# A change to a kernel

A Trainium2 kernel in raw Bass. Each change is traced through the code before it is run; then its result is given, and at the end why.

## The inputs

The reference program's inputs, by name, type and shape:

~~~text
L0_attn_x: float32 [2, 512, 256]
L0_attn_w_qkv: float32 [768, 256]
L0_attn_w_out: float32 [256, 256]
L0_ffn_Wg: float32 [16, 256]
L0_ffn_W1: float32 [16, 176, 256]
L0_ffn_W3: float32 [16, 176, 256]
L0_ffn_W2: float32 [16, 256, 176]
L0_ffn_Ws1: float32 [352, 256]
L0_ffn_Ws3: float32 [352, 256]
L0_ffn_Ws2: float32 [256, 352]
L0_c: float32 [2, 256]
L0_wmod: float32 [256, 1536]
L1_attn_Wq: float32 [256, 256]
L1_attn_bq: float32 [256]
L1_attn_Wk: float32 [16, 256]
L1_attn_bk: float32 [16]
L1_attn_Wv: float32 [16, 256]
L1_attn_bv: float32 [16]
L1_attn_Wo: float32 [256, 256]
L1_attn_bo: float32 [256]
L1_ffn_w12: float32 [8, 256, 256]
L1_ffn_w3: float32 [8, 256, 128]
L1_ffn_router_w: float32 [8, 256]
L1_ffn_expert_bias: float32 [8]
L1_ffn_sw1: float32 [1024, 256]
L1_ffn_sw2: float32 [1024, 256]
L1_ffn_sw3: float32 [256, 1024]
L1_c: float32 [2, 256]
L1_wmod: float32 [256, 1536]
~~~

## The kernel

This version passes the check below. Parts that the changes do not touch are left out, as marked.

~~~python
from contextlib import ExitStack
import numpy as np
import concourse.bass as bass
from concourse import mybir
F32 = mybir.dt.float32
F32R = mybir.dt.float32r
I32 = mybir.dt.int32
ACT = mybir.ActivationFunctionType
ALU = mybir.AluOpType
X = mybir.AxisListType.X
P = 128
B, S, D = 2, 512, 256
KC = D // P
NT = S // P
H, DH = 16, 16
# ... lines 16 to 28 stand in the diff
TILES = [-(-(EXPERTS[l] * INTER[l] + SHARED[l]) // P) for l in range(2)]
TW = 2 * D + D
SELK = 64
SELW = TW + P
ONES_ROW = 48
RSQRT_MAGIC = float(0x5F3759DF)
def build(nc, io, out):
    ctx = ExitStack()
    with ctx:
        def sb(name, shape, dt=F32):
            return ctx.enter_context(nc.sbuf_tensor(name, shape, dt))
# ... lines 40 to 54 stand in the diff
        ct = sb("ct", [P, 2, KC, B])
        sc = sb("sc", [P, 2, KC, B])
# ... lines 57 to 63 left out
        wqkv = [sb(f"wqkv_{n}", [P, KC, 3 * D], F32R) for n in ("hi", "lo")]
        wout = [[sb(f"wout{l}_{n}", [P, KC, D], F32R) for n in ("hi", "lo")] for l in range(2)]
        wq1 = [sb(f"wq1_{n}", [P, KC, D], F32R) for n in ("hi", "lo")]
# ... lines 67 to 80 left out
        hF = sb("hF", [P, KC, B, S])
# ... lines 82 to 100 stand in the diff
        ez = sb("ez", [P, NT, 16])
# ... lines 102 to 107 left out
        cparts = sb("cparts", [P, B, NT, SELK])
        cT = sb("cT", [SELK, B, S], F32R)
        fw = [sb(f"fw_raw{s}", [P, SELW]) for s in range(2)]
        fwR = [[sb(f"fw{s}_{n}", [P, TW], F32R) for n in ("hi", "lo")] for s in range(2)]
# ... lines 112 to 120 stand in the diff
        consts = sem("consts")
        split = sem("split")
        pool_order = sem("pool_order")
        dve_order = sem("dve_order")
        act_order = sem("act_order")
        sc_done = sem("sc_done")
        scb_done = sem("scb_done")
        mod_ps = sem("mod_ps")
        modT_taken = sem("modT_taken")
        gate_taken = sem("gate_taken")
        xn_ready = sem("xn_ready")
        xt_ready = sem("xt_ready")
        h_ready = sem("h_ready")
        hi_ready = sem("hi_ready")
        hl_ready = sem("hl_ready")
        proj = sem("proj")
        qhi = sem("qhi")
        qlo = sem("qlo")
# ... lines 139 to 145 stand in the diff
        oT_hi = sem("oT_hi")
        oT_lo = sem("oT_lo")
        y_ps = sem("y_ps")
        x_new = sem("x_new")
        lg_ps = sem("lg_ps")
        z_ready = sem("z_ready")
        ez_ready = sem("ez_ready")
        cp_ready = sem("cp_ready")
        cT_ps = sem("cT_ps")
        cT_ready = sem("cT_ready")
        out_written = sem("out_written")
# ... lines 157 to 170 stand in the diff
                sp.dma_start(dst, src).then_inc(loaded[name], 16)
            load("ct", ct[:, :, :, :], io["ct"])
            load("x0", x[:, 0, :, :], io["x"][0:S, :].rearrange("(t p) d -> p t d", p=P))
# ... lines 174 to 188 left out
            load("ebias", ebias[:, :], io["ebias"].partition_broadcast(P))
# ... lines 190 to 221 stand in the diff
                sp.dma_start(fw[s][:, :], io[f"ffn{l}"][bass.ds(i, 1), :, :].rearrange("a p n -> (a p) n"))\
                    .then_inc(ff[l][f"w{s}"], 16)
            def load_ffn_all(l):
                for s in range(2):
                    load_ffn(l, 0, s, s)
                with sp.Fori(1, TILES[l] // 2) as p:
                    for s in range(2):
                        load_ffn(l, p, s, 2 * p + s)
                if TILES[l] % 2:
# ... lines 231 to 267 stand in the diff
                sp.dma_start(out[b * S:(b + 1) * S, :].rearrange("(t p) d -> p t d", p=P), x[:, b, :, :])\
                    .then_inc(out_written, 16)
            sp.wait_ge(out_written, 16 * B)
        @block.gpsimd
        def _(pool):
            order = [0]
            def then(ins):
                order[0] += 1
                ins.then_inc(pool_order, 1)
                pool.wait_ge(pool_order, order[0])
# ... lines 278 to 299 stand in the diff
                if not (isinstance(p, int) and p == 0):
                    pool.wait_ge(f["w2"], 2 * (2 * p + s - 1))
                nc.gpsimd.tensor_tensor(fsel[s][:, :], fw[s][0:SELK, TW:SELW], zeroR[0:SELK, :].bitcast(F32), ALU.add)
                nc.gpsimd.tensor_copy(fwR[s][0][:, :], fw[s][:, 0:TW]).then_inc(f["hi_w"], 1)
# ... lines 304 to 317 left out
        def _(pe):
            def ge(s, value):
                if not (isinstance(value, int) and value <= 0):
                    pe.wait_ge(s, value)
# ... lines 322 to 330 left out
            for l in range(2):
                pe.wait_ge(loaded[f"wmod{l}"], 16)
                for j in range(8):
                    col = (0, 1, 3, 4)[j // 2] * D + (j % 2) * P
# ... lines 335 to 340 left out
                for g in range(2):
                    for b in range(B):
                        col = (2, 5)[g] * D
# ... lines 344 to 360 left out
            for b in range(B):
                pe.wait_ge(hl_ready, 2 * b + 2)
                pe.wait_ge(split, 1)
                for m in range(4):
                    if b == 0:
                        pe.wait_ge(gate_taken, 4)
                    else:
                        pe.wait_ge(qlo, m + 1)
                    product(PS[:, m, :], lambda a, c: wqkv[a][:, c, m * P:(m + 1) * P],
                            lambda a, c: hR[a][:, c, b, :], KC).then_inc(proj, 1)
                for t in range(NT):
                    ins = product(PS[:, 4 + 2 * b + t // 2, (t % 2) * D:(t % 2 + 1) * D],
                                  lambda a, c: hR[a][:, c, b, t * P:(t + 1) * P],
# ... lines 374 to 479 stand in the diff
                for b in range(B):
# ... lines 481 to 493 left out
            def router(l):
                E = EXPERTS[l]
# ... lines 496 to 509 left out
            def ffn(l):
# ... lines 511 to 534 left out
                def pair(p):
                    for s in range(2):
                        up(p, s, 0)
                        if s == 1:
                            down(p, 0, 1)
                        elif not (isinstance(p, int) and p == 0):
                            down(p - 1, 1, 1)
                        up(p, s, 1)
                        down(p, s, 0)
# ... lines 544 to 563 left out
            for b in range(B):
# ... lines 565 to 575 left out
                for t in range(NT):
                    for c in range(KC):
                        ins = nc.tensor.matmul(PS[:, 3, t * DH:(t + 1) * DH], hF[:, c, b, t * P:(t + 1) * P],
                                               wkv1[:, c, DH:2 * DH], start=c == 0, stop=c == KC - 1)
# ... lines 580 to 586 stand in the diff
            ffn(1)
        @block.scalar
        def _(act):
            def ge(s, value):
                if not (isinstance(value, int) and value <= 0):
                    act.wait_ge(s, value)
            act.wait_ge(loaded["ct"], 16)
            nc.scalar.activation(sc[:, :, :, :], ct[:, :, :, :], ACT.Silu).then_inc(sc_done, 1)
            for l in range(2):
                act.wait_ge(mod_ps, 2 * l + 2)
                for g in range(2):
                    nc.scalar.activation(gate[:, l, g, :, :].rearrange("p b d -> p (b d)"), PS[:, 2 * l + g, :],
                                         ACT.Copy, scale=2.0).then_inc(gate_taken, 1)
            def norm_high(n):
                for b in range(B):
                    for c in range(KC):
                        act.wait_ge(h_ready, 2 * (2 * n + b) + c + 1)
# ... lines 604 to 668 stand in the diff
                        act.wait_ge(y_ps, 4 * l + 2)
                    for c in range(KC):
                        act.wait_ge(oT_ps, 4 * l + 2 * b + c + 1)
                        nc.scalar.activation(oTR[0][:, c, :], PS[:, 2 * b + c, :], ACT.Copy).then_inc(oT_hi, 1)
            def combine(l):
                for b in range(B):
                    act.wait_ge(cT_ps, 2 * l + b + 1)
                    nc.scalar.activation(cT[:, b, :], PS[0:SELK, 2 * b + 1, :], ACT.Copy).then_inc(cT_ready, 1)
            def ffn(l):
# ... lines 678 to 686 left out
                def pair(p):
                    for s in range(2):
                        for b in range(B):
                            unit(p, s, b)
# ... lines 691 to 698 left out
            for b in range(B):
                act.wait_ge(z_ready, b + 1)
                nc.scalar.activation(ez[:, :, :], lg[:, :, :], ACT.Exp).then_inc(ez_ready, 1)
# ... lines 702 to 706 left out
            nc.scalar.activation(bqs[:, :], bq[:, :], ACT.Copy, scale=SCALE).then_inc(act_order, 1)
            act.wait_ge(act_order, 1)
# ... lines 709 to 715 stand in the diff
                        .then_inc(qF_ready, 1)
                act.wait_ge(proj, 6 * B + 4 * b + 3)
                nc.scalar.activation(qF[0:DH, 2, :], PS[0:DH, 2, :], ACT.Identity, bias=bk[:, :]).then_inc(qF_ready, 1)
                for m in range(3):
# ... lines 720 to 726 stand in the diff
                act.wait_ge(lg_ps, B + b + 1)
# ... lines 728 to 735 left out
        def _(dve):
            order = [0]
            def then(ins):
                order[0] += 1
                ins.then_inc(dve_order, 1)
                dve.wait_ge(dve_order, order[0])
            def ge(s, value):
                if not (isinstance(value, int) and value <= 0):
                    dve.wait_ge(s, value)
            tt, ts, stt = nc.vector.tensor_tensor, nc.vector.tensor_scalar, nc.vector.scalar_tensor_tensor
# ... lines 746 to 786 left out
            def modulation():
                dve.wait_ge(mod_ps, 3)
# ... lines 789 to 794 left out
            for b in range(B):
                for m in range(4):
                    dve.wait_ge(qhi, 4 * b + m + 1)
                    stt(qkR[1][:, m, :], PS[:, m, :], SCALE if m < 2 else 1.0, qkR[0][:, m, :].bitcast(F32),
                        ALU.mult, ALU.subtract).then_inc(qlo, 1)
            g = gate[:, :, :, :, :].rearrange("p l g b d -> p (l g b d)")
            dve.wait_ge(gate_taken, 4)
# ... lines 802 to 869 stand in the diff
                    dve.wait_ge(done, count(i))
# ... lines 871 to 898 left out
            def combine_parts(b, c, E):
                then(nc.vector.tensor_copy(cR[:, :, 0:E], c))
                hi = cR[:, :, 0:E].bitcast(F32)
                nc.vector.tensor_copy(cparts[:, b, :, 0:E], hi)
                tt(cparts[:, b, :, 16:16 + E], c, hi, ALU.subtract).then_inc(cp_ready, 1)
            def router0():
                E, G = EXPERTS[0], 4
# ... lines 906 to 928 left out
            def router1():
                E = EXPERTS[1]
# ... lines 931 to 942 left out
            def ffn(l):
                f = ff[l]
                def unit(p, s, b):
# ... lines 946 to 953 left out
                    tt(hidR[b][1], hid[b], hidR[b][0].bitcast(F32), ALU.subtract).then_inc(f["lo"], 1)
                def pair(p):
                    for s in range(2):
                        for b in range(B):
                            unit(p, s, b)
# ... lines 959 to 969 left out
            ffn(0)
# ... lines 971 to 977 stand in the diff
                    dve.wait_ge(qhi, 4 * B + 3 * b + m + 1)
                    tt(qkR[1][0:rows, m, :], qF[0:rows, m, :], qkR[0][0:rows, m, :].bitcast(F32), ALU.subtract)\
                        .then_inc(qlo, 1)
                dve.wait_ge(proj, 6 * B + 4 * b + 4)
                tt(V1[:, :, b, 0:DH], PS[:, 3, 0:NT * DH].rearrange("p (t d) -> p t d", d=DH),
                   bv[:, :].unsqueeze(1).to_broadcast([P, NT, DH]), ALU.add).then_inc(v1_taken, 1)
# ... lines 984 to 988 left out
def shape_tables():
    q = np.arange(P)[:, None]
    c = np.arange(KEYS0)[None, :]
    band = (c >= q) & (c <= q + WIN)
# ... lines 993 to 999 stand in the diff
    for l in range(2):
        s = np.zeros((TILES[l], P, P), np.float32)
        for row in range(EXPERTS[l] * INTER[l] + SHARED[l]):
# ... lines 1003 to 1047 left out
~~~

## The check

Each version is built for the chip and then run in the instruction-level simulator with its race detector on. The run must end, and the outputs must be finite and agree with the reference within bounds. A version can fail by a data race, a semaphore race, a deadlock, NaN or inf, wrong values, a read of memory that it has not written, or a refusal by the build. The simulator fills memory that was never written with NaN and refuses most reads of bytes that still belong to an earlier tile.

## Change 1, to the kernel above

~~~diff
--- before.py
+++ after.py
@@ -16,13 +16,21 @@
 UNITS = B * H
 WIN = 64
 KEYS0 = P + WIN
-NEG = -1.0e30
+NEG = -2.0 ** 100
 EPS = 1e-5
 SCALE = DH ** -0.5
 VW = DH + 1
+ROWS = 4 * DH
+ROWSM = ROWS + 2
+SLOTS = 4
+QUADS = UNITS // SLOTS
+BQ = QUADS // B
+QP = 2 * P
 WIDTH1 = [2 * P, 2 * P, 3 * P, 4 * P]
 BANK1 = [(0, 0), (0, 2 * P), (1, 0), (2, 0)]
-BLOCKS1 = [(qt, kb) for qt in range(NT) for kb in range(qt + 1)]
+ORDER1 = [0, 1, 3, 2]
+SPAN1 = sum((NT - kb) * P for kb in range(NT))
+START1 = {kb: sum((NT - j) * P for j in ORDER1[:i]) for i, kb in enumerate(ORDER1)}
 EXPERTS = [16, 8]
 INTER = [176, 128]
 SHARED = [352, 1024]
@@ -40,15 +48,18 @@
         def sem(name):
             return ctx.enter_context(nc.semaphore(name))
         PS = ctx.enter_context(nc.psum_tensor("PS", [P, 8, 512], F32))
-        qk0_scr = nc.dram_tensor("qk0_scr", [UNITS, 2, DH, 2, S], F32, kind="Internal").ap()
-        q1_scr = nc.dram_tensor("q1_scr", [UNITS, 2, DH, S], F32, kind="Internal").ap()
+        qk0_scr = nc.dram_tensor("qk0_scr", [UNITS, ROWS, 2, S], F32, kind="Internal").ap()
+        q1_scr = nc.dram_tensor("q1_scr", [UNITS, ROWS, S], F32, kind="Internal").ap()
         k1_scr = nc.dram_tensor("k1_scr", [B, 2, DH, S], F32, kind="Internal").ap()
+        mx_scr = [nc.dram_tensor(f"mx{l}_scr", [UNITS, 2, S], F32, kind="Internal").ap() for l in range(2)]
         x = sb("x", [P, B, NT, D])
         ident = sb("ident", [P, P])
         identR = sb("identR", [P, P], F32R)
-        maskR = sb("maskR", [P, 2 * KEYS0 + 2 * P], F32R)
+        maskR = sb("maskR", [P, 3 * KEYS0 + 3 * P], F32R)
         mask0 = [maskR[:, KEYS0:2 * KEYS0], maskR[:, 0:KEYS0]]
-        mask1 = maskR[:, 2 * KEYS0:]
+        mask0T = maskR[:, 2 * KEYS0:3 * KEYS0]
+        mask1 = maskR[:, 3 * KEYS0:3 * KEYS0 + 2 * P]
+        mask1T = maskR[:, 3 * KEYS0 + 2 * P:]
         zeroR = sb("zeroR", [P, P], F32R)
         tri = sb("tri", [P, 16, 16])
         rowvalid = sb("rowvalid", [P, 1])
@@ -82,19 +93,17 @@
         hR = [sb(f"h_{n}", [P, KC, B, S], F32R) for n in ("hi", "lo")]
         qkR = [sb(f"qk_{n}", [P, 4, S], F32R) for n in ("hi", "lo")]
         qF = w_raw[:, :, :].rearrange("p k n -> p (k n)").rearrange("p (m t) -> p m t", t=S)
-        qk = [sb(f"qk_slot{s}", [64, 2 * S + WIN], F32R) for s in range(2)]
-        k1 = sb("k1", [64, B, S], F32R)
+        qk = [sb(f"qk_slot{s}", [ROWSM, 2 * S + WIN], F32R) for s in range(SLOTS)]
+        k1 = sb("k1", [ROWSM, B, S], F32R)
         V = sb("V", [P, NT, UNITS, VW])
         V1 = sb("V1", [P, NT, B, VW])
-        mx = [sb(f"mx{s}", [P, NT]) for s in range(2)]
-        sh = [sb(f"sh{s}", [P, NT, KEYS0]) for s in range(2)]
-        W1SUM = sum(WIDTH1)
-        OFF1 = [sum(WIDTH1[:i]) for i in range(NT)]
-        pr = [sb(f"pr{s}", [P, W1SUM]) for s in range(2)]
+        nmx = sb("nmx", [P, UNITS * NT])
+        mxT = [sb(f"mxT_{n}", [H * NT, B, P], F32R) for n in ("hi", "lo")]
+        pr = [sb(f"pr{s}", [P, SPAN1]) for s in range(2)]
         scb = pr[0][:, 0:2 * KC * B * P].rearrange("p (n q) -> p n q", q=P)
-        pT = [sb(f"pT{s}", [P, 10, P]) for s in range(2)]
         rden = [sb(f"rden{s}", [P, NT]) for s in range(2)]
         o_nat = sb("o_nat", [P, NT, UNITS, DH])
+        mask_raw = o_nat[:, :, :, :].rearrange("p t u d -> p (t u d)")[:, 0:3 * KEYS0 + 3 * P]
         oTR = [w[:, :, :].rearrange("p k n -> p (k n)")[:, 0:KC * S].rearrange("p (c t) -> p c t", t=S) for w in wqkv]
         ytmp = xn
         lg = sb("lg", [P, NT, 16])
@@ -112,9 +121,8 @@
         fsel = [sb(f"fsel{s}", [SELK, P], F32R) for s in range(2)]
         gact = [pr[b][:, 0:S] for b in range(B)]
         gu = [pr[b][:, S:2 * S] for b in range(B)]
-        hid = [sh[b][:, :, :].rearrange("p t k -> p (t k)")[:, 0:S] for b in range(B)]
+        hid = [o_nat[:, :, :, :].rearrange("p t u d -> p (t u d)")[:, b * S:(b + 1) * S] for b in range(B)]
         hidR = [[qkR[a][:, b, :] for a in range(2)] for b in range(B)]
-        mask_raw = fw[0][:, 0:2 * KEYS0 + 2 * P]
         in_names = ["ct", "wmod0", "wmod1", "x0", "x1", "wqkv", "ident", "mask", "tri", "rowvalid", "wout0", "wq1",
                     "wkv1", "wout1", "wg0", "wg1", "bq", "bk", "bv", "bo", "ebias"]
         loaded = {n: sem(f"ld_{n}") for n in in_names}
@@ -139,7 +147,9 @@
         v_taken = sem("v_taken")
         v1_taken = sem("v1_taken")
         qF_ready = sem("qF_ready")
-        scr_written = sem("scr_written")
+        scr0_written = [sem(f"scr0_written{m}") for m in range(4)]
+        scr1_written = sem("scr1_written")
+        pr_zero = sem("pr_zero")
         k1_loaded = sem("k1_loaded")
         o_all = sem("o_all")
         oT_ps = sem("oT_ps")
@@ -157,14 +167,12 @@
         at = []
         for l in range(2):
             at.append({n: sem(f"at{l}_{n}") for n in (
-                "qk0", "qk1", "s", "sh", "nb", "p", "pt", "pts", "ptd", "o", "rd", "od")})
+                "qk0", "qk1", "qk2", "qk3", "s", "mxd", "mt", "mhi", "mlo", "mw0", "mw1", "st", "p", "o", "rd", "od")})
         ff = []
         for l in range(2):
             ff.append({n: sem(f"ff{l}_{n}") for n in (
                 "w0", "w1", "hi_w", "split", "g", "u", "c", "silu", "gu", "hid", "hi", "lo", "w2")})
         block = ctx.enter_context(nc.Block())
-        def pairs(count):
-            return count // 2
         @block.sync
         def _(sp):
             def load(name, dst, src):
@@ -190,32 +198,64 @@
             for n, (name, w) in enumerate((("wout0", D), ("wq1", D), ("wout1", D))):
                 sp.wait_ge(split, n + 1)
                 load(name, w_raw[:, :, 0:w], io[name].rearrange("k p n -> p k n"))
+            PLACES = (((0, 3), (1, 2)), ((0, 2), (1, 3)))
             for b in range(B):
                 for m in range(4):
-                    heads = qk0_scr[b * H + 8 * (m % 2):b * H + 8 * (m % 2) + 8, :, :, m // 2, :]
-                    for p, done in ((0, qhi), (1, qlo)):
+                    u = b * H + 8 * (m % 2)
+                    for part, done in ((0, qhi), (1, qlo)):
                         sp.wait_ge(done, 4 * b + m + 1)
-                        sp.dma_start(heads[:, p, :, :], qkR[p][:, m, :].bitcast(F32)).then_inc(scr_written, 16)
-            def load_qk0(n, s):
-                if not (isinstance(n, int) and n == 0):
-                    sp.wait_ge(at[0]["s"], 2 * n + s - 1)
-                u = 2 * n + s
-                both = qk0_scr[bass.ds(u, 1), :, :, :, :].rearrange("u l r a t -> (u l r) a t")
-                lo = qk0_scr[bass.ds(u, 1), 1, :, 0, :].rearrange("u r t -> (u r) t")
-                hi = qk0_scr[bass.ds(u, 1), 0, :, 0, :].rearrange("u r t -> (u r) t")
-                arrived = at[0][f"qk{s}"]
-                q, k = qk[s][:, 0:S].bitcast(F32), qk[s][:, S + WIN:].bitcast(F32)
-                sp.dma_start(q[0:32, :], both[:, 0, :]).then_inc(arrived, 16)
-                sp.dma_start(q[32:48, :], lo).then_inc(arrived, 16)
-                sp.dma_start(q[48:64, :], hi).then_inc(arrived, 16)
-                sp.dma_start(k[0:32, :], both[:, 1, :]).then_inc(arrived, 16)
-                sp.dma_start(k[32:64, :], both[:, 1, :]).then_inc(arrived, 16)
-            sp.wait_ge(scr_written, 16 * 8 * B)
-            for s in range(2):
-                load_qk0(0, s)
-            with sp.Fori(1, UNITS // 2) as n:
-                for s in range(2):
-                    load_qk0(n, s)
+                        for row in PLACES[m // 2][part]:
+                            sp.dma_start(qk0_scr[u:u + 8, row * DH:(row + 1) * DH, m // 2, :],
+                                         qkR[part][:, m, :].bitcast(F32)).then_inc(scr0_written[m], 16)
+            def load_scores(l, g, s):
+                per = (1, 3)[l]
+                if not (isinstance(g, int) and g == 0):
+                    sp.wait_ge(at[l]["s"], per * (4 * g + s - 3))
+                load_rows(l, 4 * g + s, s)
+            def load_rows(l, u, s):
+                if l == 0:
+                    dst = qk[s][0:ROWS, :].bitcast(F32)
+                    src = qk0_scr[bass.ds(u, 1), :, :, :].rearrange("u r a t -> (u r) a t")
+                    both = bass.AP(dst.tensor, dst.offset, [dst.ap[0], [S + WIN, 2], [1, S]])
+                    sp.dma_start(both, src).then_inc(at[l][f"qk{s}"], 16)
+                else:
+                    sp.dma_start(qk[s][0:ROWS, 0:S].bitcast(F32),
+                                 q1_scr[bass.ds(u, 1), :, :].rearrange("u r t -> (u r) t")).then_inc(at[l][f"qk{s}"], 16)
+            def load_keys_major(l, g, s):
+                per = (1, 2)[l]
+                if isinstance(g, int) and g == 0:
+                    sp.wait_ge(at[l]["s"], (1, 3)[l] * (UNITS - 3 + s))
+                else:
+                    sp.wait_ge(at[l]["st"], per * (4 * g + s - 3))
+                u = 4 * g + s
+                load_rows(l, u, s)
+                sp.dma_start(qk[s][ROWS:ROWSM, 0:S].bitcast(F32),
+                             mx_scr[l][bass.ds(u, 1), :, :].rearrange("u r t -> (u r) t")).then_inc(at[l][f"qk{s}"], 16)
+            def load_attention(l):
+                for s in range(SLOTS):
+                    load_scores(l, 0, s)
+                with sp.Fori(1, BQ) as g:
+                    for s in range(SLOTS):
+                        load_scores(l, g, s)
+                if l == 0:
+                    for m in range(4):
+                        sp.wait_ge(scr0_written[m], 16 * 4 * B)
+                with sp.Fori(BQ, QUADS) as g:
+                    for s in range(SLOTS):
+                        load_scores(l, g, s)
+                sp.wait_ge(at[l]["mw0"], 16 * 2)
+                for s in range(SLOTS):
+                    load_keys_major(l, 0, s)
+                with sp.Fori(1, BQ) as g:
+                    for s in range(SLOTS):
+                        load_keys_major(l, g, s)
+                sp.wait_ge(at[l]["mw1"], 16 * 2)
+                with sp.Fori(BQ, QUADS) as g:
+                    for s in range(SLOTS):
+                        load_keys_major(l, g, s)
+            for m in range(4):
+                sp.wait_ge(scr0_written[m], 16 * 4)
+            load_attention(0)
             def load_ffn(l, p, s, i):
                 if not (isinstance(p, int) and p == 0):
                     sp.wait_ge(ff[l]["split"], 2 * p + s - 1)
@@ -231,37 +271,21 @@
                     load_ffn(l, TILES[l] // 2, 0, TILES[l] - 1)
             load_ffn_all(0)
             for b in range(B):
-                for p, done in ((0, qhi), (1, qlo)):
+                for part, done in ((0, qhi), (1, qlo)):
                     sp.wait_ge(done, 4 * B + 3 * b + 3)
                     for c in range(KC):
-                        sp.dma_start(q1_scr[b * H + 8 * c:b * H + 8 * c + 8, p, :, :],
-                                     qkR[p][:, c, :].bitcast(F32))\
-                            .then_inc(scr_written, 16)
-                    sp.dma_start(k1_scr[b, p, :, :], qkR[p][0:DH, 2, :].bitcast(F32)).then_inc(scr_written, 16)
-            sp.wait_ge(scr_written, 16 * (8 * B + 6 * B))
+                        u = b * H + 8 * c
+                        for row in PLACES[0][part]:
+                            sp.dma_start(q1_scr[u:u + 8, row * DH:(row + 1) * DH, :], qkR[part][:, c, :].bitcast(F32))\
+                                .then_inc(scr1_written, 16)
+                    sp.dma_start(k1_scr[b, part, :, :], qkR[part][0:DH, 2, :].bitcast(F32)).then_inc(scr1_written, 16)
+            sp.wait_ge(scr1_written, 16 * 10 * B)
             for b in range(B):
                 for r in range(2):
                     sp.dma_start(k1[32 * r:32 * r + 32, b, :].bitcast(F32),
                                  k1_scr[b, :, :, :].rearrange("l r t -> (l r) t")).then_inc(k1_loaded, 16)
-            def load_q1(n, s):
-                if not (isinstance(n, int) and n == 0):
-                    sp.wait_ge(at[1]["s"], 3 * (2 * n + s - 1))
-                else:
-                    sp.wait_ge(at[0]["s"], UNITS)
-                u = 2 * n + s
-                arrived = at[1][f"qk{s}"]
-                q = qk[s][:, 0:S].bitcast(F32)
-                sp.dma_start(q[0:32, :], q1_scr[bass.ds(u, 1), :, :, :].rearrange("u l r t -> (u l r) t"))\
-                    .then_inc(arrived, 16)
-                sp.dma_start(q[32:48, :], q1_scr[bass.ds(u, 1), 1, :, :].rearrange("u r t -> (u r) t"))\
-                    .then_inc(arrived, 16)
-                sp.dma_start(q[48:64, :], q1_scr[bass.ds(u, 1), 0, :, :].rearrange("u r t -> (u r) t"))\
-                    .then_inc(arrived, 16)
-            for s in range(2):
-                load_q1(0, s)
-            with sp.Fori(1, UNITS // 2) as n:
-                for s in range(2):
-                    load_q1(n, s)
+            sp.wait_ge(at[0]["st"], UNITS)
+            load_attention(1)
             load_ffn_all(1)
             for b in range(B):
                 sp.wait_ge(x_new, 3 * B + b + 1)
@@ -278,22 +302,29 @@
             nc.gpsimd.memset(cparts[:, :, :, :], 0.0).then_inc(consts, 1)
             nc.gpsimd.memset(V[:, :, :, :], 1.0).then_inc(consts, 1)
             nc.gpsimd.memset(V1[:, :, :, :], 1.0).then_inc(consts, 1)
-            for s in range(2):
-                nc.gpsimd.memset(pT[s][:, :, :], 0.0).then_inc(consts, 1)
+            for s in range(SLOTS):
                 nc.gpsimd.memset(qk[s][:, :].bitcast(F32), 0.0).then_inc(consts, 1)
             nc.gpsimd.memset(zeroR[:, :].bitcast(F32), 0.0).then_inc(consts, 1)
+            pool.wait_ge(consts, 8)
+            nc.gpsimd.memset(cparts[:, :, :, ONES_ROW:ONES_ROW + 1], 1.0).then_inc(consts, 1)
             pool.wait_ge(loaded["ident"], 16)
             nc.gpsimd.tensor_copy(identR[:, :], ident[:, :]).then_inc(consts, 1)
             pool.wait_ge(loaded["mask"], 16)
             nc.gpsimd.tensor_copy(maskR[:, :], mask_raw).then_inc(consts, 1)
-            pool.wait_ge(consts, 10)
-            nc.gpsimd.memset(cparts[:, :, :, ONES_ROW:ONES_ROW + 1], 1.0).then_inc(consts, 1)
+            for i, rows in enumerate([k1[ROWS:ROWSM, :, :]] + [qk[s][ROWS:ROWSM, S + WIN:] for s in range(SLOTS)]):
+                pool.wait_ge(consts, 11 + i)
+                nc.gpsimd.memset(rows.bitcast(F32), 1.0).then_inc(consts, 1)
+            pool.wait_ge(consts, 16)
             for name, pair, w in (("wqkv", wqkv, 3 * D), ("wout0", wout[0], D), ("wq1", wq1, D),
                                   ("wout1", wout[1], D)):
                 pool.wait_ge(loaded[name], 16)
                 then(nc.gpsimd.tensor_copy(pair[0][:, :, :], w_raw[:, :, 0:w]))
                 nc.gpsimd.tensor_tensor(pair[1][:, :, :], w_raw[:, :, 0:w], pair[0][:, :, :].bitcast(F32),
                                         ALU.subtract).then_inc(split, 1)
+            pool.wait_ge(mod_ps, 4)
+            for s in range(2):
+                nc.gpsimd.memset(pr[s][:, 0:NT * QP].rearrange("p (t k) -> p t k", k=QP)[:, :, KEYS0:], 0.0)\
+                    .then_inc(pr_zero, 1)
             def split_tile(l, p, s):
                 f = ff[l]
                 pool.wait_ge(f[f"w{s}"], 16 * (p + 1))
@@ -374,106 +405,111 @@
                                   lambda a, c: wqkv[a][:, c, 2 * D:3 * D], KC)
                     if t % 2:
                         ins.then_inc(proj, 1)
-            def scores0(n, s):
-                a = at[0]
-                ge(a[f"qk{s}"], 16 * 5 * (n + 1))
-                ge(a["sh"], 2 * n + s - 1)
-                for t in range(NT):
-                    dst = PS[:, 2 * s + t // 2, (t % 2) * KEYS0:(t % 2 + 1) * KEYS0]
-                    nc.tensor.matmul(dst, identR[:, :], mask0[t == 0], start=True, stop=False)
-                    ins = nc.tensor.matmul(dst, qk[s][:, t * P:(t + 1) * P],
-                                           qk[s][:, S + t * P:S + t * P + KEYS0], start=False, stop=True)
-                ins.then_inc(a["s"], 1)
-            def transposes0(n, s):
-                a = at[0]
-                u = 2 * n + s
-                ge(a["p"], u + 1)
-                ge(a["pts"], u)
-                for t in range(NT):
-                    p = pr[s][:, t * KEYS0:(t + 1) * KEYS0]
-                    if t:
-                        nc.tensor.transpose(PS[0:WIN, 5, t * P:(t + 1) * P], p[:, 0:WIN], ident[:, :])
-                    ins = nc.tensor.transpose(PS[:, 4, t * P:(t + 1) * P], p[:, WIN:], ident[:, :])
-                ins.then_inc(a["pt"], 1)
-            def values0(n, s):
-                a = at[0]
-                u = 2 * n + s
-                ge(a["pts"], u + 1)
+            def scores(l, g, s, b):
+                a = at[l]
+                u = 4 * g + s
+                ge(a[f"qk{s}"], 16 * (g + 1))
+                if l == 0:
+                    ge(a["mxd"], u - 1)
+                    for t in range(NT):
+                        dst = PS[:, 2 * (s % 2) + t // 2, (t % 2) * KEYS0:(t % 2 + 1) * KEYS0]
+                        nc.tensor.matmul(dst, qk[s][0:ROWS, t * P:(t + 1) * P],
+                                         qk[s][0:ROWS, S + t * P:S + t * P + KEYS0], start=True, stop=False)
+                        ins = nc.tensor.matmul(dst, identR[:, :], mask0[t == 0], start=False, stop=True)
+                    ins.then_inc(a["s"], 1)
+                    return
+                ge(a["mxd"], 3 * (u - 1))
+                for qt in range(NT):
+                    bank, col = BANK1[qt]
+                    bank += 3 * (s % 2)
+                    diagonal = WIDTH1[qt] - qt * P
+                    nc.tensor.matmul(PS[:, bank, col:col + WIDTH1[qt]], qk[s][0:ROWS, qt * P:(qt + 1) * P],
+                                     k1[0:ROWS, b, 0:WIDTH1[qt]], start=True, stop=True)
+                    ins = nc.tensor.matmul(PS[:, bank, col + qt * P:col + WIDTH1[qt]], identR[:, :],
+                                           mask1[:, 0:diagonal], start=False, stop=True, skip_group_check=True)
+                    if qt:
+                        ins.then_inc(a["s"], 1)
+            def max_rows(l, b):
+                a = at[l]
+                pe.wait_ge(a["mxd"], (1, 3)[l] * H * (b + 1))
+                if b:
+                    pe.wait_ge(a["mlo"], 1)
+                nc.tensor.transpose(PS[0:H * NT, 6, 0:P], nmx[:, b * H * NT:(b + 1) * H * NT], ident[:, :])\
+                    .then_inc(a["mt"], 1)
+            def keys_major(l, g, s, b):
+                a = at[l]
+                u = 4 * g + s
+                ge(a[f"qk{s}"], 16 * QUADS + 32 * (g + 1))
+                if l == 0:
+                    ge(a["p"], u - 1)
+                    for kb in range(NT):
+                        dst = PS[:, 2 * (s % 2) + kb // 2, (kb % 2) * KEYS0:(kb % 2 + 1) * KEYS0]
+                        nc.tensor.matmul(dst, qk[s][:, S + WIN + kb * P:S + WIN + (kb + 1) * P],
+                                         qk[s][:, kb * P:kb * P + KEYS0], start=True, stop=False)
+                        ins = nc.tensor.matmul(dst, identR[:, :], mask0T, start=False, stop=True)
+                    ins.then_inc(a["st"], 1)
+                    return
+                for i, kb in enumerate(ORDER1):
+                    if i < 2:
+                        ge(a["p"], 2 * (u - 2) + i + 1)
+                    n = (NT - kb) * P
+                    bank, col = 3 * (s % 2) + START1[kb] // S, START1[kb] % S
+                    nc.tensor.matmul(PS[:, bank, col:col + n], k1[:, b, kb * P:(kb + 1) * P], qk[s][:, kb * P:S],
+                                     start=True, stop=True)
+                    ins = nc.tensor.matmul(PS[:, bank, col:col + P], identR[:, :], mask1T, start=False, stop=True,
+                                           skip_group_check=True)
+                    if i in (0, NT - 1):
+                        ins.then_inc(a["st"], 1)
+            def values(l, g, s, b):
+                a = at[l]
+                u = 4 * g + s
+                h = s % 2
+                ge(a["p"], (l + 1) * (u + 1))
                 ge(a["od"], u - 1)
                 for t in range(NT):
-                    dst = PS[:, 6 + s, t * VW:(t + 1) * VW]
-                    ins = nc.tensor.matmul(dst, pT[s][:, t, :], V[:, t, bass.ds(u, 1), :].rearrange("p a w -> p (a w)"),
-                                           start=True, stop=t == 0)
-                    if t:
-                        ins = nc.tensor.matmul(dst, pT[s][:, NT + t, :],
-                                               V[:, t - 1, bass.ds(u, 1), :].rearrange("p a w -> p (a w)"),
-                                               start=False, stop=True)
+                    dst = PS[:, 6 + h, t * VW:(t + 1) * VW]
+                    if l == 0:
+                        blocks = [(t, t * QP)] + [(t - 1, (t - 1) * QP + P)] * (t > 0)
+                    else:
+                        blocks = [(kb, START1[kb] + (t - kb) * P) for kb in range(t + 1)]
+                    for i, (kb, col) in enumerate(blocks):
+                        v = V1[:, kb, b, :] if l else V[:, kb, bass.ds(u, 1), :].rearrange("p a w -> p (a w)")
+                        ins = nc.tensor.matmul(dst, pr[h][:, col:col + P], v, start=i == 0, stop=i == len(blocks) - 1)
                 ins.then_inc(a["o"], 1)
-            def scores1(n, s):
-                a = at[1]
-                u = 2 * n + s
-                b = n // (H // 2)
-                ge(a[f"qk{s}"], 16 * 3 * (n + 1))
-                for qt in range(NT):
-                    bank, col = BANK1[qt]
-                    if qt != 1:
-                        ge(a["p"], 4 * (u - 1) + (2, 0, 3, 4)[qt])
-                    dst = PS[:, bank, col:col + WIDTH1[qt]]
-                    diagonal = WIDTH1[qt] - qt * P
-                    nc.tensor.matmul(PS[:, bank, col + qt * P:col + WIDTH1[qt]], identR[:, :],
-                                     mask1[:, 0:diagonal], start=True, stop=True)
-                    ins = nc.tensor.matmul(dst, qk[s][:, qt * P:(qt + 1) * P],
-                                           k1[:, bass.ds(b, 1), 0:WIDTH1[qt]].rearrange("p a w -> p (a w)"),
-                                           start=False, stop=True, skip_group_check=True)
-                    if qt:
-                        ins.then_inc(a["s"], 1)
-            def transposes1(n, s):
-                a = at[1]
-                u = 2 * n + s
-                ge(a["p"], 4 * u + 4)
-                for i, (qt, kb) in enumerate(BLOCKS1):
-                    if i == 0:
-                        ge(a["pts"], u)
-                    if i == 4:
-                        ge(a["ptd"], u)
-                    ins = nc.tensor.transpose(PS[:, 3 + i // 4, (i % 4) * P:(i % 4 + 1) * P],
-                                              pr[s][:, OFF1[qt] + kb * P:OFF1[qt] + (kb + 1) * P], ident[:, :])
-                    if i in (3, 9):
-                        ins.then_inc(a["pt"], 1)
-            def values1(n, s):
-                a = at[1]
-                u = 2 * n + s
-                b = n // (H // 2)
-                ge(a["pts"], u + 1)
-                ge(a["ptd"], u + 1)
-                ge(a["od"], u - 1)
-                for i, (qt, kb) in enumerate(BLOCKS1):
-                    ins = nc.tensor.matmul(PS[:, 6 + s, qt * VW:(qt + 1) * VW], pT[s][:, i, :],
-                                           V1[:, kb, bass.ds(b, 1), :].rearrange("p a w -> p (a w)"),
-                                           start=kb == 0, stop=kb == qt)
-                ins.then_inc(a["o"], 1)
-            def attention(scores, transposes, values):
-                last = UNITS // 2 - 1
-                def pair(n):
-                    scores(n, 1)
-                    transposes(n, 0)
-                    if not (isinstance(n, int) and n == 0):
-                        values(n - 1, 1)
-                    if not (isinstance(n, int) and n == last):
-                        scores(n + 1, 0)
-                    transposes(n, 1)
-                    values(n, 0)
-                scores(0, 0)
-                pair(0)
-                pair(1)
-                with pe.Fori(2, last) as n:
-                    pair(n)
-                pair(last)
-                values(last, 1)
+            def attention(l):
+                def first(g, b):
+                    for s in range(SLOTS):
+                        scores(l, g, s, b)
+                def second(g, b):
+                    for s in range(SLOTS):
+                        if s < SLOTS - 1:
+                            keys_major(l, g, s + 1, b)
+                        elif isinstance(g, int) and g == BQ - 1:
+                            keys_major(l, g + 1, 0, 1)
+                        elif not (isinstance(g, int) and g == QUADS - 1):
+                            keys_major(l, g + 1, 0, b)
+                        values(l, g, s, b)
+                first(0, 0)
+                with pe.Fori(1, BQ) as g:
+                    first(g, 0)
+                first(BQ, 1)
+                max_rows(l, 0)
+                with pe.Fori(BQ + 1, QUADS) as g:
+                    first(g, 1)
+                max_rows(l, 1)
+                keys_major(l, 0, 0, 0)
+                pe.wait_ge(at[l]["mlo"], B)
+                second(0, 0)
+                with pe.Fori(1, BQ - 1) as g:
+                    second(g, 0)
+                second(BQ - 1, 0)
+                with pe.Fori(BQ, QUADS - 1) as g:
+                    second(g, 1)
+                second(QUADS - 1, 1)
             pe.wait_ge(qlo, 4 * B)
             pe.wait_ge(v_taken, 2 * B)
-            pe.wait_ge(consts, 11)
-            attention(scores0, transposes0, values0)
+            pe.wait_ge(consts, 16)
+            attention(0)
             def out_projection(l):
                 pe.wait_ge(at[l]["od"], UNITS)
                 pe.wait_ge(split, (2, 4)[l])
@@ -580,7 +616,7 @@
                 ins.then_inc(proj, 1)
             pe.wait_ge(k1_loaded, 16 * 2 * B)
             pe.wait_ge(v1_taken, B)
-            attention(scores1, transposes1, values1)
+            attention(1)
             out_projection(1)
             norm_transposes(3)
             router(1)
@@ -604,65 +640,55 @@
                         nc.scalar.activation(hR[0][:, c, b, :], hF[:, c, b, :], ACT.Copy).then_inc(hi_ready, 1)
             norm_high(0)
             for b in range(B):
-                if b:
-                    act.wait_ge(scr_written, 16 * 8)
                 for m in range(4):
                     act.wait_ge(proj, 6 * b + m + 1)
+                    if b:
+                        act.wait_ge(scr0_written[m], 16 * 4)
                     nc.scalar.activation(qkR[0][:, m, :], PS[:, m, :], ACT.Copy, scale=SCALE if m < 2 else 1.0)\
                         .then_inc(qhi, 1)
                 for i in range(2):
                     act.wait_ge(proj, 6 * b + 4 + i + 1)
-                    act.wait_ge(consts, 11)
+                    act.wait_ge(consts, 16)
                     for j in range(2):
                         ins = nc.scalar.activation(
                             V[:, 2 * i + j, b * H:(b + 1) * H, 0:DH],
                             PS[:, 4 + 2 * b + i, j * D:(j + 1) * D].rearrange("p (h d) -> p h d", d=DH), ACT.Copy)
                     ins.then_inc(v_taken, 1)
-            def exp0(n, s):
-                a = at[0]
-                u = 2 * n + s
-                ge(a["sh"], u + 1)
-                ge(a["pt"], u - 1)
-                nc.scalar.activation(pr[s][:, 0:NT * KEYS0], sh[s][:, :, :].rearrange("p t k -> p (t k)"), ACT.Exp)\
-                    .then_inc(a["p"], 1)
-            def evacuate0(n, s):
-                a = at[0]
-                u = 2 * n + s
-                ge(a["pt"], u + 1)
+            def max_high(l, b):
+                a = at[l]
+                act.wait_ge(a["mt"], b + 1)
+                nc.scalar.activation(mxT[0][:, b, :], PS[0:H * NT, 6, 0:P], ACT.Copy).then_inc(a["mhi"], 1)
+                for part, done in ((0, "mhi"), (1, "mlo")):
+                    act.wait_ge(a[done], b + 1)
+                    act.dma_start(mx_scr[l][b * H:(b + 1) * H, part, :].rearrange("u (t q) -> u t q", q=P),
+                                  mxT[part][:, b, :].bitcast(F32)).then_inc(a[f"mw{b}"], 16)
+            def exponentials(l, g, s):
+                a = at[l]
+                u = 4 * g + s
+                h = s % 2
                 ge(a["o"], u - 1)
-                nc.scalar.activation(pT[s][:, 0:NT, :].rearrange("p t q -> p (t q)"), PS[:, 4, :], ACT.Copy)
-                nc.scalar.activation(pT[s][WIN:P, NT + 1:2 * NT, :].rearrange("p t q -> p (t q)"), PS[0:WIN, 5, P:],
-                                     ACT.Copy).then_inc(a["pts"], 1)
-            def exp1(n, s):
-                a = at[1]
-                u = 2 * n + s
-                ge(a["pt"], 2 * (u - 1))
-                for qt in range(NT):
-                    bank, col = BANK1[qt]
-                    if qt != 1:
-                        ge(a["nb"], 3 * u + bank + 1)
-                    nc.scalar.activation(pr[s][:, OFF1[qt]:OFF1[qt] + WIDTH1[qt]], PS[:, bank, col:col + WIDTH1[qt]],
-                                         ACT.Exp, bias=mx[s][:, qt:qt + 1]).then_inc(a["p"], 1)
-            def evacuate1(n, s):
-                a = at[1]
-                u = 2 * n + s
-                ge(a["pt"], 2 * u + 1)
-                ge(a["o"], u - 1)
-                nc.scalar.activation(pT[s][:, 0:4, :].rearrange("p t q -> p (t q)"), PS[:, 3, :], ACT.Copy)\
-                    .then_inc(a["pts"], 1)
-            def attention(exp, evacuate):
-                def pair(n):
-                    exp(n, 0)
-                    if not (isinstance(n, int) and n == 0):
-                        evacuate(n - 1, 1)
-                    exp(n, 1)
-                    evacuate(n, 0)
-                pair(0)
-                pair(1)
-                with act.Fori(2, UNITS // 2) as n:
-                    pair(n)
-                evacuate(UNITS // 2 - 1, 1)
-            attention(exp0, evacuate0)
+                if l == 0:
+                    ge(a["st"], u + 1)
+                    nc.scalar.activation(
+                        pr[h][:, 0:NT * QP].rearrange("p (a t k) -> p a t k", t=2, k=QP)[:, :, :, 0:KEYS0],
+                        PS[:, 2 * h:2 * h + 2, 0:2 * KEYS0].rearrange("p a (t k) -> p a t k", k=KEYS0), ACT.Exp)\
+                        .then_inc(a["p"], 1)
+                    return
+                flat = PS[:, 3 * h:3 * h + 3, :].rearrange("p a q -> p (a q)")
+                for i, (lo, hi) in enumerate(((0, S), (S, SPAN1))):
+                    ge(a["st"], 2 * u + i + 1)
+                    nc.scalar.activation(pr[h][:, lo:hi], flat[:, lo:hi], ACT.Exp).then_inc(a["p"], 1)
+            def attention(l):
+                def quad(g):
+                    for s in range(SLOTS):
+                        exponentials(l, g, s)
+                for b in range(B):
+                    max_high(l, b)
+                quad(0)
+                with act.Fori(1, QUADS) as g:
+                    quad(g)
+            act.wait_ge(pr_zero, 2)
+            attention(0)
             def out_high(l):
                 for b in range(B):
                     if b:
@@ -709,7 +735,7 @@
             for b in range(B):
                 if b:
                     act.wait_ge(qlo, 4 * B + 3)
-                    act.wait_ge(scr_written, 16 * (8 * B + 6))
+                    act.wait_ge(scr1_written, 16 * 10)
                 for m in range(KC):
                     act.wait_ge(proj, 6 * B + 4 * b + m + 1)
                     nc.scalar.activation(qF[:, m, :], PS[:, m, :], ACT.Identity, bias=bqs[:, m:m + 1], scale=SCALE)\
@@ -720,7 +746,7 @@
                     rows = P if m < 2 else DH
                     act.wait_ge(qF_ready, 3 * b + m + 1)
                     nc.scalar.activation(qkR[0][0:rows, m, :], qF[0:rows, m, :], ACT.Copy).then_inc(qhi, 1)
-            attention(exp1, evacuate1)
+            attention(1)
             out_high(1)
             norm_high(3)
             for b in range(B):
@@ -802,68 +828,58 @@
             ts(gsign, g, 0.0, 0.5, ALU.is_ge, ALU.subtract)
             then(stt(gabs, g, -1.0, g, ALU.mult, ALU.max))
             then(stt(g, gabs, 0.5, gsign, ALU.max, ALU.mult))
-            def maxima0(n, s):
-                a = at[0]
-                u = 2 * n + s
-                ge(a["s"], u + 1)
-                scores = PS[:, 2 * s:2 * s + 2, 0:2 * KEYS0].rearrange("p a (t k) -> p a t k", k=KEYS0)
-                top = mx[s][:, :].rearrange("p (a t) -> p a t", t=2)
-                nc.vector.tensor_reduce(top, scores, X, ALU.max).then_inc(a["nb"], 1)
-                ge(a["nb"], u + 1)
-                ge(a["p"], u - 1)
-                tt(sh[s][:, :, :].rearrange("p (a t) k -> p a t k", t=2), scores,
-                   top.unsqueeze(3).to_broadcast([P, 2, 2, KEYS0]), ALU.subtract).then_inc(a["sh"], 1)
-            def maxima1(n, s):
-                a = at[1]
-                u = 2 * n + s
-                ge(a["p"], 4 * (u - 1))
+            def maxima(l, g, s):
+                a = at[l]
+                u = 4 * g + s
+                h = s % 2
+                if l == 0:
+                    ge(a["s"], u + 1)
+                    nc.vector.tensor_reduce(
+                        nmx[:, bass.ds(NT * u, NT)].rearrange("p (a t) -> p a t", t=2),
+                        PS[:, 2 * h:2 * h + 2, 0:2 * KEYS0].rearrange("p a (t k) -> p a t k", k=KEYS0), X, ALU.max,
+                        negate=True).then_inc(a["mxd"], 1)
+                    return
                 for bank, qt, k, w in ((0, 0, 2, 2 * P), (1, 2, 1, 3 * P), (2, 3, 1, 4 * P)):
                     ge(a["s"], 3 * u + bank + 1)
-                    nc.vector.tensor_reduce(mx[s][:, qt:qt + k], PS[:, bank, 0:k * w].rearrange("p (t k) -> p t k", k=w),
-                                            X, ALU.max, negate=True).then_inc(a["nb"], 1)
-            def evacuate1(n, s):
-                a = at[1]
-                u = 2 * n + s
-                ge(a["pt"], 2 * u + 2)
-                ge(a["o"], u - 1)
-                nc.vector.tensor_copy(pT[s][:, 4:10, :].rearrange("p t q -> p (t q)"),
-                                      PS[:, 4:6, :].rearrange("p a q -> p (a q)")[:, 0:6 * P]).then_inc(a["ptd"], 1)
-            def normalise(l, n, s):
+                    nc.vector.tensor_reduce(nmx[:, bass.ds(NT * u + qt, k)],
+                                            PS[:, 3 * h + bank, 0:k * w].rearrange("p (t k) -> p t k", k=w),
+                                            X, ALU.max, negate=True).then_inc(a["mxd"], 1)
+            def max_low(l, b):
                 a = at[l]
-                u = 2 * n + s
+                dve.wait_ge(a["mhi"], b + 1)
+                tt(mxT[1][:, b, :], PS[0:H * NT, 6, 0:P], mxT[0][:, b, :].bitcast(F32), ALU.subtract)\
+                    .then_inc(a["mlo"], 1)
+            def normalise(l, g, s):
+                a = at[l]
+                u = 4 * g + s
+                h = s % 2
                 ge(a["o"], u + 1)
-                o = PS[:, 6 + s, 0:NT * VW].rearrange("p (t w) -> p t w", w=VW)
-                nc.vector.reciprocal(rden[s][:, :], o[:, :, DH]).then_inc(a["rd"], 1)
+                o = PS[:, 6 + h, 0:NT * VW].rearrange("p (t w) -> p t w", w=VW)
+                nc.vector.reciprocal(rden[h][:, :], o[:, :, DH]).then_inc(a["rd"], 1)
                 ge(a["rd"], (l + 1) * u + 1)
                 if l:
-                    tt(rden[s][:, 0:1], rden[s][:, 0:1], rowvalid[:, :], ALU.mult).then_inc(a["rd"], 1)
+                    tt(rden[h][:, 0:1], rden[h][:, 0:1], rowvalid[:, :], ALU.mult).then_inc(a["rd"], 1)
                     ge(a["rd"], 2 * u + 2)
                 tt(o_nat[:, :, bass.ds(u, 1), :].rearrange("p t u d -> p t (u d)"), o[:, :, 0:DH],
-                   rden[s][:, :].unsqueeze(2).to_broadcast([P, NT, DH]), ALU.mult).then_inc(a["od"], 1)
+                   rden[h][:, :].unsqueeze(2).to_broadcast([P, NT, DH]), ALU.mult).then_inc(a["od"], 1)
             def attention(l):
-                def step(n, s):
-                    if l == 0:
-                        maxima0(n, s)
-                    else:
-                        maxima1(n, s)
-                        if s:
-                            evacuate1(n, 0)
-                        elif not (isinstance(n, int) and n == 0):
-                            evacuate1(n - 1, 1)
-                    if not (isinstance(n, int) and n == 0):
-                        normalise(l, n - 1, s)
-                def pair(n):
-                    step(n, 0)
-                    step(n, 1)
-                pair(0)
-                pair(1)
-                with dve.Fori(2, UNITS // 2) as n:
-                    pair(n)
-                last = UNITS // 2 - 1
-                if l:
-                    evacuate1(last, 1)
-                normalise(l, last, 0)
-                normalise(l, last, 1)
+                def first(g):
+                    for s in range(SLOTS):
+                        maxima(l, g, s)
+                def second(g):
+                    for s in range(SLOTS):
+                        normalise(l, g, s)
+                first(0)
+                with dve.Fori(1, BQ) as g:
+                    first(g)
+                first(BQ)
+                max_low(l, 0)
+                with dve.Fori(BQ + 1, QUADS) as g:
+                    first(g)
+                max_low(l, 1)
+                second(0)
+                with dve.Fori(1, QUADS) as g:
+                    second(g)
             attention(0)
             def gated(b, l, which, banks, done, count):
                 for i in range(2):
@@ -971,7 +987,7 @@
             norm(2)
             dve.wait_ge(loaded["bv"], 16)
             dve.wait_ge(loaded["rowvalid"], 16)
-            dve.wait_ge(consts, 11)
+            dve.wait_ge(consts, 16)
             for b in range(B):
                 for m in range(3):
                     rows = P if m < 2 else DH
@@ -993,7 +1009,8 @@
     later = np.where(band, 0.0, NEG)
     first = np.where(band & (c >= WIN), 0.0, NEG)
     causal = np.where(np.arange(P)[None, :] < q, 0.0, NEG)
-    mask = np.concatenate([first, later, causal, np.full((P, P), NEG)], 1).astype(np.float32)
+    bandT = np.where((c >= q) & (c <= q + WIN), 0.0, NEG)
+    mask = np.concatenate([first, later, bandT, causal, np.full((P, P), NEG), causal.T], 1).astype(np.float32)
     tri = np.broadcast_to(np.tril(np.ones((16, 16)), -1), (P, 16, 16)).astype(np.float32)
     rowvalid = (q > 0).astype(np.float32)
     sel = []
~~~

### Trace

1. Hunks, in order.
- Constants: `NEG=-2**100`, `ROWS=64`, `ROWSM=66`, `SLOTS=4`, `QUADS=8`, `BQ=4`, `SPAN1=1280`, `START1={0:0,1:512,3:896,2:1024}`.
- Scratch reshaped, `mx_scr` new, `maskR` 960 columns.
- Four `qk` slots of 66 rows; `nmx`, `mxT` new; `sh`, `pT`, `mx` gone; `mask_raw` and `hid` move into `o_nat`.
- Semaphores `scr0_written[m]`, `scr1_written`, `pr_zero`, new `at` names.
- SP: `PLACES`, two load passes per layer.
- Pool: `consts` to 16, zeroing of `pr`.
- PE: `scores`, `max_rows` (bank 6), `keys_major`, `values`.
- ACT: `max_high`, `exponentials`. DVE: `maxima`, `max_low`, `normalise`.
- Host: `bandT`, `causal.T`.

2. Space. Per partition, removed: `sh` 6144, `pT` 10240, `pr` 2×512 = 1024 bytes. Added: `qk` 2×4352, `maskR` 1280, `nmx` 512, `mxT` 2048. The total shrinks by about 4.8 KiB.

3. `consts`. 3+4+1 = 8 memsets, met by `wait_ge(consts, 8)`; `cparts` ones 9, `identR` 10, `maskR` 11; five ones-memsets behind waits 11..15 bring 16. The ones in `qk[s][64:66, 576:]` land after the zeroing of the slot, ordered by the wait on 8. All consumers wait 16. `mask_raw` in `o_nat` is read at count 11; `normalise` first writes `o_nat` behind `o`, which PE raises after `consts` 16. The line that loads `mask` is left out; 3×192+3×128 = 960 matches the host table.

4. Layer-0 scratch. Each (b, m) issues four DMAs on `scr0_written[m]`, 64 in all. Can b=1 increments meet the wait on 64? Those DMAs need `qhi >= 4+m+1`, raised only after ACT's `wait_ge(scr0_written[m], 16 * 4)`. So 64 means batch 0. DVE rewrites `qkR[1]` behind the same `qhi`. SP waits 128 before unit 16. `scr1_written`: 2×(4+1) DMAs = 160 per batch, matching `16 * 10` and `16 * 10 * B`.

5. `PLACES`. q rows: hi, lo, lo, hi. k rows: hi, lo, hi, lo, as in `k1`. The contraction gives hi·hi, lo·lo, lo·hi, hi·lo, all four terms. `both` steps 576 within the row: columns 0..511 and 576..1087 of 1088, leaving the pad 512..575 zero.

6. Slot reuse. Pass one, unit u loads after `s >= per*(u-3)`, so unit u-4 is done: u=4 needs 1 (3 in layer 1), u=31 needs 28 (84). Pass two, g=0: `s >= 29+s`, the end of unit 28+s. Later `st >= per*(u-3)` with 1 or 2 increments per unit, as PE raises them (`i in (0, NT - 1)`). PE waits `16*(g+1)`, then 128+32(g+1): 160 at g=0, 384 at g=7, both DMAs in full, and the next load into that slot is held until PE has used it. Layer 1 starts behind `at[0]["st"] >= 32`. Stale max rows are outside `[0:ROWS]` in pass one.

7. Pass-one PSUM. Layer 0 alternates banks 0-1 and 2-3; `mxd >= u-1` frees the pair of u-2. Layer 1 alternates 0-2 and 3-5 with `mxd >= 3*(u-1)`; DVE reads bank 0 after qt=1 while PE writes the next bank. Bank 3 was freed by `v1_taken`. In bank 0 the `start=True` of qt=1 clears the bank's bits, as the Trainium skill's "PSUM — Partial Sum Buffer" describes, but qt=0's mask matmul has already added and the data stays. Mask widths are 256, 128, 128, 128, inside `mask1`.

8. Max rows. `max_rows(l,0)` waits `mxd >= 16` (48), reading `nmx[:, 0:64]` while DVE writes columns from 64 up. Bank 6: PE writes, ACT reads behind `mt`, DVE behind `mhi`, never together. The second transpose waits `mlo >= 1`; `values` of unit 0 follows `wait_ge(at[l]["mlo"], B)`. ACT waits `mhi` and `mlo` before each DMA; SP waits `mw0`, `mw1` at 32 before units 0 and 16. Partition h*4+t maps to `u (t q)`, the order of `nmx` column `NT*u+t`.

9. A cycle? PE finishes `first(BQ,1)`, needing `mxd >= 18`, which DVE gives in `first(BQ)` before `max_low`. PE then transposes, ACT raises `mhi`, DVE proceeds. In pass two PE runs keys(0), keys(1), values(0), keys(2): exp(0) needs only `st >= 1`, values(0) `p >= 1`, keys(2) `p >= 1`, exp(2) `o >= 1`. At g=3 the lookahead is `keys_major(l, 4, 0, 1)`, with the right batch; at g=7 there is none. Pool reaches `pr_zero` after four splits, whose loads precede the scratch writes on SP. Waits inside `Fori` have g ≥ 1 and stay positive. Every wait has an earlier producer.

10. Pass-two hazards. Layer 0: keys(u) waits `p >= u-1`, exp of u-2 on the same banks. Layer 1: bank 0 waits 2(u-2)+1; banks 1 and 2 wait 2(u-2)+2. kb=1 fills bank 1 columns 0..383, kb=3 columns 384..511, kb=2 bank 2 columns 0..255, so `flat[0:1280]` is fully written. `pr[h]` is rewritten after `o >= u-1`; bank 6+h and `rden[h]` are covered by `od >= u-1` in `values`.

11. Unwritten `pr`? Layer-0 `values` reads block (t-1)*256+128..+255; exp writes up to 191, Pool zeroes 192..255. `scb` shares `pr[0]`; the memset waits `mod_ps >= 4`, the last modulation count ACT waits for; the matmuls reading `scb` are left out. ACT waits `pr_zero` 2, and PE follows through `p`. Layer 1 writes all 1280 columns itself. `hid` in `o_nat[0:1024]` is used in `ffn`, whose deciding lines are left out; it stands after the projection that consumes `o_nat`.

12. Values. Old band: key = tP+c-64, query tP+q, so query-key lies in 0..64. `bandT`: key kbP+q, query kbP+c, c-q in 0..64, the same. At kb=3 columns 512..575 are zero pad queries, finite and never read by `values`. Ones rows add -max hi and lo. Layer-1 query 0 is fully masked: its max is -2^100, `nmx` is 2^100, hi is exact and lo is 0; the key-major sum 2^100 plus mask -2^100 is 0, exp is 1, the denominator 128, and `rowvalid` zeroes the row. No inf arises. Layer-1 column `START1[kb]+(t-kb)*P` is query block t under key block kb.

13. Operands. The transpose writes fp32 to PSUM; Pool touches SBUF only, its five ones-memsets starting at partition 64; DMAs from ACT are plain F32 copies; every matmul output stays within 512 columns of one bank. On a float32r contraction over 66 partitions the Trainium skill does not say.

14. Weighing. No race, cycle, unwritten read or index slip follows from the printed lines. The riskiest new access is bank 6, shared by the max transpose and `values`, closed by `pe.wait_ge(at[l]["mlo"], B)`; next is the zero tail of `pr`, closed by `act.wait_ge(pr_zero, 2)`. Residual risk lies in a build refusal or the omitted lines. The version is expected to pass.

Verdict before the run: it passes the check (chance of passing: 73 in 100).

### Result

The version passed the check.

## Why change 1 passed

A near version failed with a data race:

~~~text
RaceCondition: Serialization hazard (Pool instruction with Q7 core 4 writing SBUF partitions 64-79 then Pool instruction with Q7 core 0 writing SBUF partitions 64-79): the earlier instruction is Pool instruction #12 and engine Pool is only synchronized with Pool instructions through #4 when the current instruction issues; two Q7 cores both reading, or both writing, the same 16 SBUF partitions at the same time can corrupt data and hang the Pool engine (seen on trn2 hardware). Make the Pool engine wait for the earlier instruction's completion before it issues the current one.
Earlier instruction:
[cut]
~~~

From that version to this one (the hunks that bear on the fault; 4 others are left out):

~~~diff
--- before.py
+++ after.py
@@ -308,6 +306,5 @@
                 nc.gpsimd.memset(qk[s][:, :].bitcast(F32), 0.0).then_inc(consts, 1)
             nc.gpsimd.memset(zeroR[:, :].bitcast(F32), 0.0).then_inc(consts, 1)
-            nc.gpsimd.memset(k1[ROWS:ROWSM, :, :].bitcast(F32), 1.0).then_inc(consts, 1)
-            pool.wait_ge(consts, 9)
+            pool.wait_ge(consts, 8)
             nc.gpsimd.memset(cparts[:, :, :, ONES_ROW:ONES_ROW + 1], 1.0).then_inc(consts, 1)
             pool.wait_ge(loaded["ident"], 16)
@@ -315,6 +312,8 @@
             pool.wait_ge(loaded["mask"], 16)
             nc.gpsimd.tensor_copy(maskR[:, :], mask_raw).then_inc(consts, 1)
-            for s in range(SLOTS):
-                nc.gpsimd.memset(qk[s][ROWS:ROWSM, S + WIN:].bitcast(F32), 1.0).then_inc(consts, 1)
+            for i, rows in enumerate([k1[ROWS:ROWSM, :, :]] + [qk[s][ROWS:ROWSM, S + WIN:] for s in range(SLOTS)]):
+                pool.wait_ge(consts, 11 + i)
+                nc.gpsimd.memset(rows.bitcast(F32), 1.0).then_inc(consts, 1)
+            pool.wait_ge(consts, 16)
             for name, pair, w in (("wqkv", wqkv, 3 * D), ("wout0", wout[0], D), ("wq1", wq1, D),
                                   ("wout1", wout[1], D)):
~~~

The delicate place was the Pool prologue, where this change adds memsets on partitions 64 and 65 only. By the message's rule, two Q7 cores writing the same 16 partitions at once can corrupt data and hang Pool. Cores count from the operand's start partition: a full-width instruction gives partitions 64-79 to core 4, one starting at `ROWS` = 64 gives them to core 0. The conflict is by partition group, so different tensors collide too. The Trainium skill's "GPSIMD Engine Reference" agrees that consecutive Pool instructions are no barrier between cores.

In the near version, `memset(k1[ROWS:ROWSM, :, :]...)` directly followed the full-width `zeroR` memset with no wait (core 4, then core 0). It is the later instruction of the reported pair: the message has Pool synchronized only through #4, so `pool.wait_ge(consts, 9)` had not yet passed, and no other write starting at partition 64 stands before that wait. The ones-memsets on `qk[s][ROWS:ROWSM, S + WIN:]` likewise followed the `maskR` copy unwaited.

This version moves all five into one loop behind `pool.wait_ge(consts, 11 + i)`. The count 11 is 8 memsets, the `cparts` ones, `identR` and `maskR`, so all eleven have finished before the first offset write. `pool.wait_ge(consts, 16)` then holds the full-width weight copies until the last offset write is done. The simulator pass settles nothing about the chip.

The trace in hindsight. The pass rested on the Pool waits that step 3 counted correctly (8, 11 to 15, 16). Step 3 credited only the wait on 8, for overlapping bytes; it and step 13 missed the core hazard that `11 + i` and the wait on 16 close. Step 2 is true. `pr` drops from 1408 to 1280 columns; removed 17,440 bytes with `mx`; added 8704 + 1280 + 512 + 2048 = 12,544, so about 4.8 KiB holds. Steps 3 and 11 rested on left-out lines (`mask` load, `scb`, `hid`). The run settles those, for the simulator only; the build accepted the 66-row float32r contraction.

To carry over. When a change adds a Pool instruction whose operand starts at a partition other than 0, check for a Pool completion wait before and after it against full-width Pool instructions covering those partitions, even on different tensors.
